# A change to a kernel

A Trainium2 kernel in Tile for eight cores. Each change is traced through the code before it is run; then its result is given, and at the end why.

## The inputs

From the reference program:

~~~python
kernel_name = 'mk_prb_d1_jaxref_r8_4b669b'
~~~

The reference program's inputs, by name, type and shape, before any split over the cores:

~~~text
L0_attn_x: bfloat16 [16, 512, 128]
L0_attn_W_qkv: bfloat16 [128, 3072]
L0_attn_b_qkv: bfloat16 [3072]
L0_attn_W_out: bfloat16 [1024, 128]
L0_attn_b_out: bfloat16 [128]
L0_ffn_wqkv: bfloat16 [2, 128, 1536]
L0_ffn_q_scale: bfloat16 [2, 64]
L0_ffn_k_scale: bfloat16 [2, 64]
L0_ffn_wo: bfloat16 [2, 512, 128]
L0_ffn_ln_g: bfloat16 [2, 128]
L0_ffn_ln_b: bfloat16 [2, 128]
L0_ffn_w1: bfloat16 [2, 128, 682]
L0_ffn_b1: bfloat16 [2, 682]
L0_ffn_w2: bfloat16 [2, 341, 128]
L0_ffn_b2: bfloat16 [2, 128]
~~~

## The kernel

This version passes the check below.

~~~python
import numpy as np
import ml_dtypes
import concourse.bass as bass
from concourse import mybir
BF = mybir.dt.bfloat16
F32 = mybir.dt.float32
ACT = mybir.ActivationFunctionType
ALU = mybir.AluOpType
def input_shard_spec():
    return {"L0_attn_x": (("core_a", "core_b", "hbm"), None, None)}
def _tables():
    D, n, win = 64, 512, 64
    half = np.arange(0, D, 2, dtype=np.float64)
    inv = 1.0 / 10000.0 ** (half / D)
    t = np.arange(n, dtype=np.float64)
    fr = t[:, None] * inv[None, :]
    fr = np.concatenate([fr, fr], -1)
    base = (half + 0.4 * D) / (1.4 * D)
    sc = base[None, :] ** ((t - n // 2) / float(win // 2))[:, None]
    sc = np.concatenate([sc, sc], -1)
    sign = np.where(np.arange(D) < D // 2, -1.0, 1.0)[None, :]
    cos, sin = np.cos(fr), np.sin(fr) * sign
    tabs = [cos * sc, sin * sc, cos / sc, sin / sc]
    out = np.stack([np.concatenate([a.T, a.T], 0) for a in tabs], 1)
    return np.ascontiguousarray(out.astype(np.float32)).astype(ml_dtypes.bfloat16)
def _consts():
    ident = np.eye(128)
    cent = np.eye(128) - 1.0 / 128
    mean = np.full((128, 128), 1.0 / 128)
    sel = np.zeros((128, 4, 128))
    for hp in range(4):
        sel[:64, hp, 2 * hp] = 1
        sel[64:, hp, 2 * hp + 1] = 1
    lm = np.zeros((128, 8, 64))
    p, q = np.arange(128)[:, None], np.arange(64)[None, :]
    bad = np.where(p < 64, q > p, q < p - 64)
    lm[:] = np.where(bad, -30000.0, 0.0)[:, None, :]
    lm[:64, 0, :] = -30000.0
    out = np.concatenate([ident, cent, mean, sel.reshape(128, 512), lm.reshape(128, 512)], 1)
    return np.ascontiguousarray(out.astype(np.float32)).astype(ml_dtypes.bfloat16)
def kernel(tc, ins, outs):
    nc = tc.nc
    V, A, G, P, S = nc.vector, nc.scalar, nc.gpsimd, nc.tensor, nc.sync
    x_d = ins["L0_attn_x"]
    out_d = outs[0]
    tab_d = nc.inline_tensor(_tables(), name="rot_tables")
    con_d = nc.inline_tensor(_consts(), name="consts")
    from contextlib import ExitStack
    with ExitStack() as es:
        es.enter_context(nc.allow_non_contiguous_dma("layouts"))
        es.enter_context(nc.allow_low_precision("bf16"))
        cp = es.enter_context(tc.tile_pool(name="const", bufs=1))
        wk = es.enter_context(tc.tile_pool(name="work", bufs=2))
        ps = es.enter_context(tc.tile_pool(name="psum", bufs=1, space=bass.MemoryType.PSUM))
        dp = es.enter_context(tc.tile_pool(name="dram", bufs=1, space=bass.MemoryType.DRAM))
        def ct(shape, name, dt=BF):
            return cp.tile(shape, dt, name=name)
        x_sb = ct([128, 8, 128], "x_sb")
        con = ct([128, 11 * 128], "con")
        ident, cent, meanm = con[:, 0:128], con[:, 128:256], con[:, 256:384]
        sel = con[:, 384:896].rearrange("p (h m) -> p h m", h=4)
        lmask = con[:, 896:1408]
        wf = [ct([128, 1536], f"wqkv{l}") for l in range(2)]
        wqkv = ct([128, 3072], "wqkv_m")
        scr = ct([4, 4, 32], "scr")
        tab = wk.tile([128, 4, 512], BF, name="tab", tag="oT", bufs=2)
        vrow = ct([23, 128], "vrow")
        b1r = ct([2, 682], "b1r")
        wo = [ct([128, 4, 128], f"wo{l}") for l in range(2)]
        w1 = [ct([128, 682], f"w1_{l}") for l in range(2)]
        FB = [(0, 114), (114, 114), (228, 113)]
        w2 = [ct([114, 3, 128], f"w2_{l}") for l in range(2)]
        wout = ct([128, 8, 128], "wout")
        def load_x(b):
            S.dma_start(out=x_sb[:, 4 * b:4 * b + 4, :], in_=x_d[b, :, :].rearrange("(p k) c -> p k c", k=4))
        def load_ffn(l):
            S.dma_start(out=wo[l][:], in_=ins["L0_ffn_wo"][l, :, :].rearrange("(h p) c -> p h c", p=128))
            S.dma_start(out=w1[l][:], in_=ins["L0_ffn_w1"][l, :, :])
            S.dma_start(out=w2[l][:, 0:2, :], in_=ins["L0_ffn_w2"][l, 0:228, :].rearrange("(j p) c -> p j c", p=114))
            S.dma_start(out=w2[l][0:113, 2, :], in_=ins["L0_ffn_w2"][l, 228:341, :])
        G.dma_start(out=vrow[0:8, :], in_=ins["L0_attn_b_qkv"][0:1024].rearrange("(h p) -> h p", p=128))
        G.dma_start(out=vrow[8:16, :], in_=ins["L0_attn_b_qkv"][2048:3072].rearrange("(h p) -> h p", p=128))
        G.dma_start(out=vrow[16:17, :], in_=ins["L0_attn_b_out"][:].rearrange("(o p) -> o p", o=1))
        G.dma_start(out=vrow[17:19, :], in_=ins["L0_ffn_ln_g"][:, :])
        G.dma_start(out=vrow[19:21, :], in_=ins["L0_ffn_ln_b"][:, :])
        G.dma_start(out=vrow[21:23, :], in_=ins["L0_ffn_b2"][:, :])
        load_x(0)
        S.dma_start(out=con[:, 0:128], in_=con_d[:, 0:128])
        load_x(1)
        S.dma_start(out=scr[0:2, 0:2, :], in_=ins["L0_ffn_q_scale"][:, :].rearrange("l (t d) -> l t d", t=2))
        S.dma_start(out=scr[2:4, 0:2, :], in_=ins["L0_ffn_k_scale"][:, :].rearrange("l (t d) -> l t d", t=2))
        S.dma_start(out=wf[0][:], in_=ins["L0_ffn_wqkv"][0, :, :])
        S.dma_start(out=tab[:], in_=tab_d[:, :, :])
        S.dma_start(out=wqkv[:, 0:2048], in_=ins["L0_attn_W_qkv"][:, 0:2048])
        S.dma_start(out=wqkv[:, 2048:], in_=ins["L0_attn_W_qkv"][:, 2048:])
        S.dma_start(out=con[:, 128:], in_=con_d[:, 128:])
        load_ffn(0)
        S.dma_start(out=b1r[:], in_=ins["L0_ffn_b1"][:, :])
        S.dma_start(out=wf[1][:], in_=ins["L0_ffn_wqkv"][1, :, :])
        S.dma_start(out=wout[:], in_=ins["L0_attn_W_out"][:, :].rearrange("(h p) c -> p h c", p=128))
        load_ffn(1)
        eps = ct([128, 1], "eps", F32)
        V.memset(eps[:], 1e-5)
        def prep_scales():
            rep = ct([4, 2, 2, 2, 32], "screp")
            for hf in range(2):
                V.tensor_copy(out=rep[:, 0, hf, :, :], in_=scr[:, 0:2, :])
                V.tensor_copy(out=rep[:, 1, hf, 0, :], in_=scr[:, 1, :])
                V.tensor_copy(out=rep[:, 1, hf, 1, :], in_=scr[:, 0, :])
            sp_ = ps.tile([128, 2, 4], F32, name="scp", tag="m", bufs=4)
            for q in range(2):
                P.matmul(sp_[:, q, :], rep[:, q, :, :, :].rearrange("p h t d -> p (h t d)"), ident[0:4, 0:4],
                         start=True, stop=True)
            V.tensor_copy(out=scf[:], in_=sp_[:])
            prep_tab(0)
        scf = ct([128, 2, 4], "scf", F32)
        def prep_tab(l):
            t = ct([128, 4, 512], f"ltab{l}")
            for i in range(4):
                col = 2 * (i // 2) + l
                V.tensor_scalar(out=t[:, i, :], in0=tab[:, i, :], scalar1=scf[:, i % 2, col:col + 1], scalar2=None, op0=ALU.mult)
            ltab.append(t)
        ltab = []
        wrot = []
        def prep_wrot(l, eng):
            wr = ct([128, 1024], f"wrot{l}")
            sv = wf[l][:, 0:1024].rearrange("p (h t d) -> p h t d", t=2, d=32)
            dv = wr[:, :].rearrange("p (h t d) -> p h t d", t=2, d=32)
            eng.tensor_copy(out=dv[:, :, 0, :], in_=sv[:, :, 1, :])
            eng.tensor_copy(out=dv[:, :, 1, :], in_=sv[:, :, 0, :])
            wrot.append(wr)
        fvec = ct([128, 23], "fvec", F32)
        vecb = ct([128, 23], "vecb")
        obias = ct([128, 1], "obias", F32)
        b1f = [ct([114, 6], f"b1f{l}", F32) for l in range(2)]
        def prep_vecs():
            vp = ps.tile([128, 24], BF, name="vecp", tag="m", bufs=4)
            P.transpose(vp[:, 0:23], vrow[:, :], ident[0:23, 0:23])
            V.tensor_copy(out=fvec[:, :], in_=vp[:, 0:23])
            V.tensor_copy(out=vecb[:], in_=vp[:, 0:23])
        def prep_mlp(l):
            bp1 = ps.tile([114, 6, 2], F32, name="b1p", tag="m", bufs=4)
            for j, (o, n) in enumerate(FB):
                for g in range(2):
                    c = slice(g * 341 + o, g * 341 + o + n)
                    P.matmul(bp1[0:n, 2 * j + g, 0:1], w1[l][:, c], vecb[:, 19 + l:20 + l], start=True, stop=False)
                    P.matmul(bp1[0:n, 2 * j + g, 0:1], b1r[:, c], ident[0:2, l:l + 1], start=False, stop=True)
            V.tensor_copy(out=b1f[l][:, 0:4], in_=bp1[:, 0:4, 0])
            V.tensor_copy(out=b1f[l][0:113, 4:6], in_=bp1[0:113, 4:6, 0])
            V.tensor_scalar(out=w1[l][:], in0=w1[l][:], scalar1=fvec[:, 17 + l:18 + l], scalar2=None, op0=ALU.mult)
        def prep_out():
            bp = ps.tile([128, 1], F32, name="bp", tag="m", bufs=4)
            for hp in range(8):
                P.matmul(bp[:], wout[:, hp, :], vecb[:, 8 + hp:9 + hp], start=(hp == 0), stop=(hp == 7))
            V.tensor_scalar(out=obias[:], in0=bp[:], scalar1=fvec[:, 16:17], scalar2=fvec[:, 22:23], op0=ALU.add, op1=ALU.add)
        xnT = ct([128, 2, 512], "xnT")
        xT = [xnT, ct([128, 2, 512], "xT1", F32)]
        hT = ct([128, 2, 516], "hT")
        st = ct([128, 8, 6], "st", F32)
        mv = ct([128, 8, 2], "mv", F32)
        rs = ct([128, 8], "rs", F32)
        xn = wk.tile([128, 8, 128], BF, name="xn", tag="otm", bufs=2)
        A.preload_act_table_set("natural_log_exp_and_others")
        G.memset(hT[64:128, :, 0:1], 0.0)
        for b in range(2):
            sl = slice(4 * b, 4 * b + 4)
            for k in range(4 * b, 4 * b + 4):
                V.bn_stats(out=st[:, k, :], in_=x_sb[:, k, :])
                V.bn_aggr(out=mv[:, k, :], in_=st[:, k, :])
            A.activation(out=rs[:, sl], in_=mv[:, sl, 1], func=ACT.Ln, bias=eps[:])
            A.activation(out=rs[:, sl], in_=rs[:, sl], func=ACT.Exp, scale=-0.5)
            tp = ps.tile([128, 512], BF, name="tp", tag=f"f{b}", bufs=2)
            for k in range(4 * b, 4 * b + 4):
                V.tensor_scalar(out=xn[:, k, :], in0=x_sb[:, k, :], scalar1=mv[:, k, 0:1], scalar2=rs[:, k:k + 1],
                                op0=ALU.subtract, op1=ALU.mult)
                P.transpose(tp[:, (k % 4) * 128:(k % 4 + 1) * 128], xn[:, k, :], ident)
            tv = tp[:].rearrange("c (k p) -> c p k", k=4)
            V.tensor_copy(out=hT[0:64, b, 0:512].rearrange("c (p k) -> c p k", k=4), in_=tv[0:64])
            V.tensor_copy(out=hT[64:128, b, 1:513].rearrange("c (p k) -> c p k", k=4), in_=tv[64:128])
            A.copy(out=xnT[:, b, :].rearrange("c (p k) -> c p k", k=4), in_=tv)
        prep_scales()
        prep_wrot(0, G)
        prep_vecs()
        va_l = [ct([128, 4, 8, 65], f"va_l{b}") for b in range(2)]
        va_m = [ct([128, 4, 8, 65], f"va_m{i}") for i in range(2)]
        for t in va_l + va_m:
            G.memset(t[:, :, :, 64:65], 1.0)
        va_s = [ct([128, 4, 520], f"va_s{b}") for b in range(2)]
        for t in va_s:
            G.memset(t[0:64, 0, :], 0.0)
        qk = [[ct([128, 576], f"qk{b}_{j}") for j in range(8)] for b in range(2)]
        for b in range(2):
            for j in range(4, 8):
                G.memset(qk[b][j][:, 0:64], 0.0)
        rdr = [[[dp.tile([8, 512], BF, name=f"rdr{l}{b}{g}") for g in range(2)] for b in range(2)] for l in range(2)]
        cnt = [0]
        cur = [0]
        def f_tile(shape, name, dt=F32):
            return ps.tile(shape, dt, name=name, tag=f"f{cur[0]}", bufs=2)
        def m_tile(shape, name, dt=F32):
            return ps.tile(shape, dt, name=name, tag="m", bufs=4)
        def s_tile(name):
            return ps.tile([128, 512], F32, name=name, tag="m", bufs=4)
        nosync = mybir.DependencyInfo(mybir.DependencyClass.NoSync, mybir.DependencyReason.DATA)
        fence = {"since": [], "last": None}
        def actx(*a, **k):
            ins = A.activation(*a, **k).ins
            if fence["last"] is not None:
                tc.add_manual_dep(ins, fence["last"], nosync, reason="act table order")
            fence["since"].append(ins.name)
            return ins
        def gelu_begin():
            fence["block"] = []
        def gelu(**k):
            ins = A.activation(func=ACT.Gelu, **k).ins
            for nm in (fence["since"] if not fence["block"] else fence["block"][-1:]):
                tc.add_manual_dep(ins, nm, nosync, reason="act table order")
            fence["block"].append(ins.name)
        def gelu_end():
            pre = A.preload_act_table_set("natural_log_exp_and_others").ins
            tc.add_manual_dep(pre, fence["block"][-1], nosync, reason="act table order")
            fence["last"] = pre.name
            fence["since"] = []
        hT1 = ct([128, 2, 512], "hT1")
        G.memset(hT1[64:128, :, 0:1], 0.0)
        fin = []
        mine = [ct([128, 512], f"mine{b}") for b in range(2)]
        every = [dp.tile([128, 8, 512], BF, name="every0"), ct([128, 8, 512], "every1")]
        FBN = FB
        def ffn_attn(l, b, hin, xin):
            def rot_tile(j):
                pa = f_tile([128, 512], "pa")
                P.matmul(pa[:], wf[l][:, j * 128:(j + 1) * 128], hin[:, b, 0:512], start=True, stop=True)
                pb = f_tile([128, 512], "pb")
                P.matmul(pb[:], wrot[l][:, j * 128:(j + 1) * 128], hin[:, b, 0:512], start=True, stop=True)
                sq = wk.tile([128, 512], BF, name=f"sq{b}", bufs=5)
                actx(out=sq[:], in_=pa[:], func=ACT.Square)
                ti = 0 if j < 4 else 2
                t1 = wk.tile([128, 512], BF, name="t1", bufs=3)
                t2 = wk.tile([128, 512], BF, name="t2", bufs=3)
                V.tensor_tensor(out=t1[:], in0=pa[:], in1=ltab[l][:, ti, :], op=ALU.mult)
                V.tensor_tensor(out=t2[:], in0=pb[:], in1=ltab[l][:, ti + 1, :], op=ALU.mult)
                t3 = qk[b][j][:, 0:512] if j < 4 else qk[b][j][:, 64:576]
                G.tensor_tensor(out=t3, in0=t1[:], in1=t2[:], op=ALU.add)
                return sq, t3
            def norm_chain(g, sqs):
                ss = f_tile([128, 512], "ss")
                for i in range(4):
                    P.matmul(ss[:], sel[:, i, :], sqs[i][:], start=(i == 0), stop=(i == 3))
                ssc = wk.tile([8, 512], F32, name="ssc", bufs=2)
                V.tensor_scalar(out=ssc[:], in0=ss[0:8, :], scalar1=1e-24, scalar2=None, op0=ALU.max)
                actx(out=ssc[:], in_=ssc[:], func=ACT.Ln)
                rr = wk.tile([8, 512], BF, name="rr", bufs=2)
                actx(out=rr[:], in_=ssc[:], func=ACT.Exp, scale=-0.5)
                dr = rdr[l][b][g]
                S.dma_start(out=dr[:, :], in_=rr[:])
                rb = wk.tile([128, 4, 512], BF, name="rb", bufs=2)
                for hf in range(2):
                    src = dr[:, :].rearrange("(j t) n -> t j n", t=2)[hf:hf + 1, :, :]
                    S.dma_start(out=rb[hf * 64:(hf + 1) * 64, :, :], in_=src.to_broadcast([64, 4, 512]))
                return rb
            def apply_norm(rb, trs):
                for i in range(4):
                    V.tensor_tensor(out=trs[i], in0=trs[i], in1=rb[:, i, :], op=ALU.mult)
            def scores(hp):
                pt = wk.tile([128, 2, 512], BF, name="ptl", bufs=2)
                sp = [f_tile([128, 512], f"sl{i}") for i in range(2)]
                for i in range(2):
                    P.matmul(sp[i][:], ident, lmask, start=True, stop=False)
                for w in range(8):
                    for i in range(2):
                        pr = slice(i * 64, (i + 1) * 64)
                        P.matmul(sp[i][:, w * 64:(w + 1) * 64], qk[b][4 + hp][pr, w * 64:w * 64 + 128],
                                 qk[b][hp][pr, w * 64:(w + 1) * 64], start=False, stop=(w == 7))
                for i in range(2):
                    actx(out=pt[:, i, :], in_=sp[i][:], func=ACT.Exp, scale=8.0)
                return pt[:].rearrange("p i (w q) -> p i w q", q=64)
            def values(hp, pv):
                for i in range(2):
                    h = 2 * hp + i
                    op = f_tile([128, 4, 65], "opl")
                    for m in range(4):
                        vv = va_s[b][:, m, h * 65:(h + 1) * 65]
                        P.matmul(op[0:64, m, :], pv[:, i, 2 * m, :], vv, start=True, stop=True)
                        P.matmul(op[64:128, m, :], pv[:, i, 2 * m + 1, :], va_l[b][:, m, h, :], start=True, stop=True)
                    rl = wk.tile([128, 4], F32, name="rl", bufs=4)
                    V.reciprocal(out=rl[:], in_=op[:, :, 64])
                    V.tensor_tensor(out=otok[:, :, h, :], in0=op[:, :, 0:64],
                                    in1=rl[:].unsqueeze(2).to_broadcast([128, 4, 64]), op=ALU.mult)
            rbs, trs = [], []
            for g in range(2):
                sqs = []
                trs.append([])
                for j in (2 * g, 2 * g + 4, 2 * g + 1, 2 * g + 5):
                    sq, t3 = rot_tile(j)
                    sqs.append(sq)
                    trs[g].append(t3)
                    yield 1.3
                rbs.append(norm_chain(g, sqs))
                if g == 0:
                    for k in range(4):
                        vp = f_tile([128, 512], "vp")
                        P.matmul(vp[:], hin[:, b, k * 128:(k + 1) * 128], wf[l][:, 1024:1536], start=True, stop=True)
                        actx(out=va_l[b][:, k, :, 0:64], in_=vp[:].rearrange("p (h d) -> p h d", d=64), func=ACT.Copy)
                        if k % 2:
                            yield 0.8
                    vflat = va_l[b][:].rearrange("p k h d -> p k (h d)")
                    S.dma_start(out=va_s[b][0:64, 1:4, :], in_=vflat[64:128, 0:3, :])
                    S.dma_start(out=va_s[b][64:128, :, :], in_=vflat[0:64, :, :])
            apply_norm(rbs[0], trs[0])
            yield 1.0
            otok = wk.tile([128, 4, 8, 64], BF, name="otok", bufs=2)
            p0 = scores(0)
            yield 1.2
            p1 = scores(1)
            yield 1.2
            apply_norm(rbs[1], trs[1])
            values(0, p0)
            yield 1.2
            p2 = scores(2)
            yield 1.2
            values(1, p1)
            yield 1.0
            p3 = scores(3)
            yield 1.2
            values(2, p2)
            yield 1.0
            values(3, p3)
            yield 1.0
            oT = wk.tile([128, 4, 512], BF, name="oT", tag="oT", bufs=2)
            for qb in range(0, 4, 2):
                tp = f_tile([128, 4, 2, 128], "tpl", BF)
                for q2 in range(2):
                    for hp in range(4):
                        P.transpose(tp[:, hp, q2, :], otok[:, qb + q2, 2 * hp:2 * hp + 2, :].rearrange("p h d -> p (h d)"), ident)
                V.tensor_copy(out=oT[:, :, qb * 128:(qb + 2) * 128], in_=tp[:].rearrange("p h q t -> p h (q t)"))
            yield 1.5
            wp = f_tile([128, 512], "wp")
            for hp in range(4):
                P.matmul(wp[:], wo[l][:, hp, :], oT[:, hp, :], start=(hp == 0), stop=(hp == 3))
            x1 = wk.tile([128, 512], F32, name="x1", bufs=2)
            V.tensor_tensor(out=x1[:], in0=wp[:], in1=xin[:, b, :], op=ALU.add)
            h2 = wk.tile([128, 512], BF, name="h2", bufs=2)
            G.memset(h2[64:128, 0:1], 0.0)
            V.tensor_copy(out=h2[0:64, :], in_=x1[0:64, :])
            V.tensor_copy(out=h2[64:128, 1:512], in_=x1[64:128, 0:511])
            hc = f_tile([128, 512], "hc")
            P.matmul(hc[:], cent, h2[:], start=True, stop=True)
            sq2 = wk.tile([128, 512], BF, name="sq2", bufs=2)
            actx(out=sq2[:], in_=hc[:], func=ACT.Square)
            vr = f_tile([128, 512], "vr")
            P.matmul(vr[:], meanm, sq2[:], start=True, stop=True)
            lr = wk.tile([128, 512], F32, name="lr", bufs=1)
            actx(out=lr[:], in_=vr[:], func=ACT.Ln, bias=eps[:])
            actx(out=lr[:], in_=lr[:], func=ACT.Exp, scale=-0.5)
            hn = wk.tile([128, 512], BF, name="hn", bufs=2)
            V.tensor_tensor(out=hn[:], in0=hc[:], in1=lr[:], op=ALU.mult)
            state[(l, b)] = (x1, hn)
            yield 4.0
        state = {}
        def mlp_stage(l, b):
            x1, hn = state[(l, b)]
            act = wk.tile([114, 3, 512], BF, name="act", bufs=2)
            for j, (o, n) in enumerate(FB):
                gp = f_tile([128, 512], "gp")
                P.matmul(gp[0:n, :], w1[l][:, 341 + o:341 + o + n], hn[:], start=True, stop=True)
                ge = wk.tile([128, 512], BF, name="ge", bufs=3)
                gelu(out=ge[0:n, :], in_=gp[0:n, :], bias=b1f[l][0:n, 2 * j + 1:2 * j + 2])
                ap_ = f_tile([128, 512], "ap_")
                P.matmul(ap_[0:n, :], w1[l][:, o:o + n], hn[:], start=True, stop=True)
                V.scalar_tensor_tensor(out=act[0:n, j, :], in0=ap_[0:n, :], scalar=b1f[l][0:n, 2 * j:2 * j + 1],
                                       in1=ge[0:n, :], op0=ALU.add, op1=ALU.mult)
            return act
        def mlp_out(l, b, act):
            x1, hn = state[(l, b)]
            if l == 0:
                yp = f_tile([128, 512], "yp")
                for j, (o, n) in enumerate(FB):
                    P.matmul(yp[:], w2[l][0:n, j, :], act[0:n, j, :], start=(j == 0), stop=(j == 2))
                V.scalar_tensor_tensor(out=xT[1][:, b, :], in0=yp[:], scalar=fvec[:, 21:22], in1=x1[:],
                                       op0=ALU.add, op1=ALU.add)
                V.tensor_copy(out=hT1[0:64, b, :], in_=xT[1][0:64, b, :])
                G.tensor_copy(out=hT1[64:128, b, 1:512], in_=xT[1][64:128, b, 0:511])
            else:
                xb = wk.tile([128, 512], BF, name="xb", bufs=2)
                V.tensor_scalar(out=xb[:], in0=x1[:], scalar1=obias[:], scalar2=None, op0=ALU.add)
                fin.append((b, xb, act))
        def finish(b, xb, act):
            cur[0] = b
            yp = f_tile([128, 4, 128], "yfin")
            for k in range(4):
                P.matmul(yp[:, k, :], xb[:, k::4], ident, start=True, stop=False)
                for j, (o, n) in enumerate(FB):
                    P.matmul(yp[:, k, :], act[0:n, j, k::4], w2[1][0:n, j, :], start=False, stop=(j == 2))
            V.tensor_tensor(out=mine[b][:].rearrange("p (k c) -> p k c", k=4), in0=yp[:], in1=ypart[:, 4 * b:4 * b + 4, :], op=ALU.add)
        def ffn(b):
            for l in range(2):
                yield from ffn_attn(l, b, hT if l == 0 else hT1, xT[l])
                gelu_begin()
                act = mlp_stage(l, b)
                gelu_end()
                mlp_out(l, b, act)
                yield 4.0
        ypart = ct([128, 8, 128], "ypart", F32)
        SOFF = {0: 0, 1: 512, 3: 896, 2: 1024}
        def mha():
            otms = {}
            def vproj(u):
                b, hh = divmod(u, 2)
                for k in range(4):
                    vp = m_tile([128, 512], "vpm")
                    P.matmul(vp[:], xnT[:, b, k * 128:(k + 1) * 128], wqkv[:, 2048 + hh * 512:2048 + (hh + 1) * 512],
                             start=True, stop=True)
                    actx(out=va_m[u % 2][:, k, :, 0:64], in_=vp[:].rearrange("p (h d) -> p h d", d=64), func=ACT.Copy)
                    if k % 2:
                        yield 1.0
            def proj(n):
                b, hp = divmod(n, 8)
                qp = m_tile([128, 512], "qp")
                P.matmul(qp[:], wqkv[:, hp * 128:(hp + 1) * 128], xnT[:, b, :], start=True, stop=True)
                qs = wk.tile([128, 512], BF, name="qs", bufs=3)
                V.tensor_scalar(out=qs[:], in0=qp[:], scalar1=fvec[:, hp:hp + 1], scalar2=None, op0=ALU.add)
                kp = m_tile([128, 512], "kp")
                P.matmul(kp[:], wqkv[:, 1024 + hp * 128:1024 + (hp + 1) * 128], xnT[:, b, :], start=True, stop=True)
                ks = wk.tile([128, 512], BF, name="ks", bufs=3)
                if hp % 2:
                    actx(out=ks[:], in_=kp[:], func=ACT.Copy)
                else:
                    V.tensor_copy(out=ks[:], in_=kp[:])
                return qs, ks
            def values(n, pt):
                u = n // 4
                if u not in otms:
                    otms[u] = wk.tile([128, 4, 8, 64], BF, name="otm", tag="otm", bufs=2)
                for i in range(2):
                    h = 2 * (n % 4) + i
                    op = m_tile([128, 4, 65], "opm")
                    for qb in range(4):
                        for kb in range(qb + 1):
                            o = SOFF[kb] + (qb - kb) * 128
                            P.matmul(op[:, qb, :], pt[:, i, o:o + 128], va_m[u % 2][:, kb, h, :], start=(kb == 0), stop=(kb == qb))
                    rl = wk.tile([128, 4], F32, name="rlm", bufs=4)
                    V.reciprocal(out=rl[:], in_=op[:, :, 64])
                    V.tensor_tensor(out=otms[u][:, :, h, :], in0=op[:, :, 0:64],
                                    in1=rl[:].unsqueeze(2).to_broadcast([128, 4, 64]), op=ALU.mult)
            def outproj(u):
                b, hh = divmod(u, 2)
                otm = otms[u]
                oT = wk.tile([128, 4, 512], BF, name="oTm", bufs=1)
                for qb in range(0, 4, 2):
                    tp = m_tile([128, 4, 2, 128], "tpm", BF)
                    for q2 in range(2):
                        for hp in range(4):
                            P.transpose(tp[:, hp, q2, :], otm[:, qb + q2, 2 * hp:2 * hp + 2, :].rearrange("p h d -> p (h d)"), ident)
                    V.tensor_copy(out=oT[:, :, qb * 128:(qb + 2) * 128], in_=tp[:].rearrange("p h q t -> p h (q t)"))
                    yield 0.9
                yp = m_tile([128, 4, 128], "ym")
                for k in range(4):
                    for hp in range(4):
                        P.matmul(yp[:, k, :], oT[:, hp, k::4], wout[:, 4 * hh + hp, :], start=(hp == 0), stop=(hp == 3))
                prev = x_sb[:, 4 * b:4 * b + 4, :] if hh == 0 else ypart[:, 4 * b:4 * b + 4, :]
                V.tensor_tensor(out=ypart[:, 4 * b:4 * b + 4, :], in0=yp[:], in1=prev, op=ALU.add)
                yield 0.5
            qk_next = proj(0)
            yield 0.8
            yield from vproj(0)
            pt_prev = None
            for n in range(16):
                qs, ks = qk_next
                pt = wk.tile([128, 2, 1280], BF, name="ptm", bufs=2)
                for u in range(3):
                    kbs = [(0, 0, 512)] if u == 0 else [(1, 0, 384), (3, 384, 128)] if u == 1 else [(2, 0, 256)]
                    w = 256 if u == 2 else 512
                    sp = [s_tile(f"sm{i}") for i in range(2)]
                    for kb, off, m in kbs:
                        for i in range(2):
                            pr = slice(i * 64, (i + 1) * 64)
                            P.matmul(sp[i][:, off:off + m], ks[pr, kb * 128:(kb + 1) * 128], qs[pr, kb * 128:512],
                                     start=True, stop=True)
                    for i in range(2):
                        actx(out=pt[:, i, u * 512:u * 512 + w], in_=sp[i][:, 0:w], func=ACT.Exp, scale=0.125)
                    for kb, off, m in kbs:
                        dv = pt[:, :, u * 512 + off:u * 512 + off + 128]
                        G.affine_select(out=dv, in_=dv, pattern=[[0, 2], [1, 128]], compare_op=ALU.is_ge,
                                        fill=0.0, base=0, channel_multiplier=-1)
                    if u == 0 and n < 15:
                        qk_next = proj(n + 1)
                    yield 1.1
                if pt_prev is not None:
                    values(n - 1, pt_prev)
                    yield 1.3
                pt_prev = pt
                if n == 0:
                    prep_tab(1)
                    prep_mlp(0)
                    prep_wrot(1, G)
                if n == 2:
                    prep_mlp(1)
                    prep_out()
                if n % 4 == 0 and n:
                    yield from outproj(n // 4 - 1)
                if n % 4 == 2 and n < 14:
                    yield from vproj(n // 4 + 1)
            values(15, pt_prev)
            yield 1.0
            yield from outproj(3)
        def weave(*gens):
            live = [[t0, g, sc, i] for i, (g, t0, sc) in enumerate(gens)]
            while live:
                e = min(live, key=lambda e: e[0])
                cur[0] = e[3]
                try:
                    e[0] += next(e[1]) * e[2]
                except StopIteration:
                    live.remove(e)
        weave((ffn(0), 0.0, 1.0), (ffn(1), 10.0, 1.0), (mha(), 0.0, 0.8))
        for a in fin:
            finish(*a)
        with tc.collective(replica_groups=[list(range(8))], shared_outs=[e[:] for e in every], sems=2) as cc:
            for b in range(2):
                cc.remote_dma_broadcast_einops(every[b][:], mine[b][:], remote_sem=cc.sems[b], repeat="R p f -> S p R f")
            for b in range(2):
                cc.wait_inc(cc.sems[b], 16, acquire=[every[b][:]])
                for r4 in range(2):
                    S.dma_start(out=out_d[b + 8 * r4:b + 8 * r4 + 7:2, :, :].rearrange("r (p k) c -> p r (k c)", k=4),
                                in_=every[b][:, 4 * r4:4 * r4 + 4, :])
~~~

## The check

Each version is built for the chip and then run in the instruction-level simulator with its race detector on. The run must end, and the outputs must be finite and agree with the reference within bounds. A version can fail by a data race, a semaphore race, a deadlock, NaN or inf, wrong values, a read of memory that it has not written, or a refusal by the build. The simulator fills memory that was never written with NaN and refuses most reads of bytes that still belong to an earlier tile. Tile gives a tile its slot at its first write; tiles of one tag take their slots in the order in which the code first writes them, while other ready work may be reordered; a deadlock over slots is found when the kernel is built.

## Change 1, to the kernel above

~~~diff
--- before.py
+++ after.py
@@ -247,7 +247,7 @@
                 ss = f_tile([128, 512], "ss")
                 for i in range(4):
                     P.matmul(ss[:], sel[:, i, :], sqs[i][:], start=(i == 0), stop=(i == 3))
-                ssc = wk.tile([8, 512], F32, name="ssc", bufs=2)
+                ssc = wk.tile([8, 512], F32, name="ssc", bufs=1)
                 V.tensor_scalar(out=ssc[:], in0=ss[0:8, :], scalar1=1e-24, scalar2=None, op0=ALU.max)
                 actx(out=ssc[:], in_=ssc[:], func=ACT.Ln)
                 rr = wk.tile([8, 512], BF, name="rr", bufs=2)
@@ -263,7 +263,7 @@
                 for i in range(4):
                     V.tensor_tensor(out=trs[i], in0=trs[i], in1=rb[:, i, :], op=ALU.mult)
             def scores(hp):
-                pt = wk.tile([128, 2, 512], BF, name="ptl", bufs=2)
+                pt = wk.tile([128, 2, 512], BF, name="ptl", tag=f"ptl{b}", bufs=2)
                 sp = [f_tile([128, 512], f"sl{i}") for i in range(2)]
                 for i in range(2):
                     P.matmul(sp[i][:], ident, lmask, start=True, stop=False)
@@ -340,7 +340,7 @@
                 P.matmul(wp[:], wo[l][:, hp, :], oT[:, hp, :], start=(hp == 0), stop=(hp == 3))
             x1 = wk.tile([128, 512], F32, name="x1", bufs=2)
             V.tensor_tensor(out=x1[:], in0=wp[:], in1=xin[:, b, :], op=ALU.add)
-            h2 = wk.tile([128, 512], BF, name="h2", bufs=2)
+            h2 = wk.tile([128, 512], BF, name="h2", tag="h2", bufs=2)
             G.memset(h2[64:128, 0:1], 0.0)
             V.tensor_copy(out=h2[0:64, :], in_=x1[0:64, :])
             V.tensor_copy(out=h2[64:128, 1:512], in_=x1[64:128, 0:511])
@@ -382,7 +382,7 @@
                 V.tensor_copy(out=hT1[0:64, b, :], in_=xT[1][0:64, b, :])
                 G.tensor_copy(out=hT1[64:128, b, 1:512], in_=xT[1][64:128, b, 0:511])
             else:
-                xb = wk.tile([128, 512], BF, name="xb", bufs=2)
+                xb = wk.tile([128, 512], BF, name="xb", tag="h2", bufs=2)
                 V.tensor_scalar(out=xb[:], in0=x1[:], scalar1=obias[:], scalar2=None, op0=ALU.add)
                 fin.append((b, xb, act))
         def finish(b, xb, act):
@@ -393,14 +393,33 @@
                 for j, (o, n) in enumerate(FB):
                     P.matmul(yp[:, k, :], act[0:n, j, k::4], w2[1][0:n, j, :], start=False, stop=(j == 2))
             V.tensor_tensor(out=mine[b][:].rearrange("p (k c) -> p k c", k=4), in0=yp[:], in1=ypart[:, 4 * b:4 * b + 4, :], op=ALU.add)
-        def ffn(b):
+        def ffn_pair(skew):
             for l in range(2):
-                yield from ffn_attn(l, b, hT if l == 0 else hT1, xT[l])
+                gs = [[skew * b, ffn_attn(l, b, hT if l == 0 else hT1, xT[l]), b] for b in range(2)]
+                t = 0.0
+                while gs:
+                    e = min(gs, key=lambda e: e[0])
+                    cur[0] = e[2]
+                    try:
+                        e[0] += next(e[1])
+                    except StopIteration:
+                        gs.remove(e)
+                        continue
+                    nt = min([e[0] for e in gs])
+                    if nt > t:
+                        yield nt - t
+                        t = nt
+                yield 2.0
                 gelu_begin()
-                act = mlp_stage(l, b)
+                acts = []
+                for b in range(2):
+                    cur[0] = b
+                    acts.append(mlp_stage(l, b))
                 gelu_end()
-                mlp_out(l, b, act)
-                yield 4.0
+                for b in range(2):
+                    cur[0] = b
+                    mlp_out(l, b, acts[b])
+                yield 2.0
         ypart = ct([128, 8, 128], "ypart", F32)
         SOFF = {0: 0, 1: 512, 3: 896, 2: 1024}
         def mha():
@@ -513,7 +532,7 @@
                     e[0] += next(e[1]) * e[2]
                 except StopIteration:
                     live.remove(e)
-        weave((ffn(0), 0.0, 1.0), (ffn(1), 10.0, 1.0), (mha(), 0.0, 0.8))
+        weave((ffn_pair(4.0), 0.0, 1.0), (mha(), 0.0, 0.72))
         for a in fin:
             finish(*a)
         with tc.collective(replica_groups=[list(range(8))], shared_outs=[e[:] for e in every], sems=2) as cc:
~~~

### Trace

1. The hunks in order.
- `ssc` goes from `bufs=2` to `bufs=1` ([8,512] F32, 2048 B per partition).
- `ptl` gets `tag=f"ptl{b}"`: two tags of two slots, 2048 B each.
- `h2` gets `tag="h2"`, still two slots of 1024 B.
- `xb` moves into that tag.
- `ffn(b)` becomes `ffn_pair(skew)`. It interleaves both `ffn_attn` generators of a layer, then runs both MLPs inside one `gelu_begin`/`gelu_end`.
- The weave goes from three generators to two, with mha scale 0.72 and skew 4.0.

2. Space. `ptl` grows by 2×2048 = 4096 B. `ssc` gives back 2048 B and `xb`'s old two slots 2×1024 = 2048 B. The net is zero. PSUM still has f0 and f1 with two banks each and m with four, eight in all.

3. Does `cur[0]` still name the right PSUM tag? The weave sets it to 0 for the pair and 1 for mha. mha uses `m_tile` and `s_tile` and the PSUM tiles of `prep_mlp` and `prep_out`, whose tag is "m". In the pair, `cur[0] = e[2]` stands directly before `next(e[1])`, and `cur[0] = b` precedes `mlp_stage` and `mlp_out`. Every resume after `yield nt - t` passes one of these before an `f_tile`. The generators bind `b` and `l` as arguments at the call, so no late binding occurs.

4. Emission times of `ffn_attn` for b=0, from its yields:
- rot tiles at 0, 1.3, 2.6, 3.9
- `norm_chain(0)` at 5.2; rest of the values projection at 6.0
- g=1 rot tiles at 6.8, 8.1, 9.4, 10.7
- `norm_chain(1)` and `apply_norm(rbs[0])` at 12.0
- scores 0 at 13.0, scores 1 at 14.2
- `apply_norm(rbs[1])` and values 0 at 15.4, scores 2 at 16.6, values 1 at 17.8, scores 3 at 18.8, values 2 at 20.0, values 3 at 21.0
- transposes at 22.0, tail at 23.5, end at 27.5

b=1 is the same plus 4.0.

5. `ptl`. Per b: p0, p1, then values(0) reads p0 before scores(2) writes p2, and values(1) reads p1 before p3. Two slots suffice per b. With a shared tag, b1's p0 at 17.0 would have competed with b0's live p1 and p2; the split tag removes that contention.

6. `rb` keeps `bufs=2` while the skew shrinks, so does it run out? First writes are: rb(b0,g0) at 5.2, rb(b1,g0) at 9.2, rb(b0,g1) at 12.0, rb(b1,g1) at 16.0. At 12.0 both slots are held: `apply_norm(rbs[0], trs[0])` for b0 is emitted just after `norm_chain(1)` in the same chunk, and b1's comes at 16.0.

So the DMA into rb(b0,g1) asks for a slot whose last reader is emitted after it. Does that reader depend on the DMA? It reads rb(b0,g0) and the g=0 `trs` (qk j = 0, 4, 1, 5), all produced earlier. Nothing in it needs rb(b0,g1), the g=1 `rr` or the g=1 `ss`. Slots go by first write and other ready work may be reordered, so the four Vector multiplies can be scheduled while the DMA waits. The slot then frees and the DMA follows. No cycle forms.

7. Next, rb(b1,g1) at 16.0: rb(b0,g1) was last read by `apply_norm(rbs[1])` emitted at 15.4, so a slot frees through already emitted work. At layer 1 all four are released and the pattern repeats. The tight point costs time but closes.

8. `ssc` with one slot. Its writer is `V.tensor_scalar`, then Ln in place, then Exp into `rr`, all in one `norm_chain` chunk. The next `ssc` (b1,g0 at 9.2) waits only on that Exp, which was emitted earlier. `rr` has two slots and is freed by its DMA to `rdr[l][b][g]`, a distinct DRAM tile per use.

9. Other tags under the skew.
- `sq{b}` has five slots per b; four are freed by `ss`.
- `t1` and `t2` are consumed in their chunk.
- `otok`: b0 at 15.4 and b1 at 19.4, two slots, read at 22.0 and 26.0.
- `oT` shares its tag with `tab`. `tab`'s last reader is `prep_tab(1)`, emitted after mha's n=0, at (0.8+2.0+3.3)×0.72 ≈ 4.4, well before oT at 22.0.
- `x1` and `hn`: two live per layer, last read in `mlp_out` and `mlp_stage` before layer 1 writes again.
- `lr` with one slot is consumed in its chunk.

10. `h2` and `xb`. The first writes are h2(0,0), h2(0,1), h2(1,0), h2(1,1), xb0, xb1. Each h2 dies at the `hc` matmul, and the xb writes come in `mlp_out(1, b)` after that. Shapes and dtype agree. Both xb tiles live to `finish`, and no later h2 follows.

11. `act` and `ge`. `act` has two slots: act(0,0) and act(0,1) are read by `yp` in `mlp_out(0, b)`. act(1,0) and act(1,1) are then held until `finish`, and no fifth is asked for. `ge` has three slots and six uses per block, each freed by its `scalar_tensor_tensor`. That op needs `ap_` in f{b}, where `gp` and `ap_` take the two banks and are freed by gelu and Vector. No later gelu is needed for an earlier one to finish.

12. The table fence. `mlp_stage` is not a generator, so no `actx` is emitted between `gelu_begin` and `gelu_end`. The first gelu depends on every name in `fence["since"]`; the five later ones chain; the preload depends on the last; later `actx` depend on the preload. Could an `actx` in `since` need something emitted after the block? The `hn` chains of both b were emitted at 23.5 and 27.5. mha's Exp calls need `ptm` slots released by values(n-2), emitted earlier, and its m banks are read in their own chunk. The edges all point forward.

13. Producers before readers. `prep_mlp(0)`, `prep_tab(1)` and `prep_wrot(1, G)` are emitted near 4.4, before the layer 0 MLP at about 33 and layer 1. `prep_mlp(1)` and `prep_out` follow at n=2, long before layer 1's MLP, so `b1f[1]` and `obias` are written before use. `hT1[:, b]` is written in `mlp_out(0, b)`, its column 0 on 64:128 by the memset. `fin` receives b=0, then b=1, and `ypart` is complete after the weave.

14. Loop ending. A finished generator is removed, `continue` returns to `while gs`, and `min` is never taken of an empty list.

15. Weighing. No operand, bank or semaphore use is new; only emission order, slots and the table fences move. The riskiest access is the rb(b0,g1) DMA, which waits on a reader emitted after it. It is closed by `apply_norm(rbs[0], trs[0])` needing nothing from that DMA. The remaining doubt is whether the builder accepts that reordering. The forecast is a pass.

Verdict before the run: it passes the check (chance of passing: 83 in 100).

### Result

The version passed the check.

## Why change 1 passed

A near version deadlocked:

~~~text
concourse.bass_interp.DeadlockException: Deadlock detected!
Tile h2_2802 (needed by I-2803, InstMemset from kernel.py::344) is waiting for a slot of tag 'h2' (without tag= or offset=, a tile's tag is its name) of pool 'work' (bufs=2); all of that tag's slots are held by h2_1378, h2_1536.
Tile ptl_1057 (needed by I-1078, InstActivation from kernel.py::207) is waiting for a slot of tag 'ptl' (without tag= or offset=, a tile's tag is its name) of pool 'work' (bufs=2); all of that tag's slots are held by ptl_951, ptl_975.
[cut]
~~~

From that version to this one:

~~~diff
--- before.py
+++ after.py
@@ -248,5 +248,5 @@
                 for i in range(4):
                     P.matmul(ss[:], sel[:, i, :], sqs[i][:], start=(i == 0), stop=(i == 3))
-                ssc = wk.tile([8, 512], F32, name="ssc", bufs=2)
+                ssc = wk.tile([8, 512], F32, name="ssc", bufs=1)
                 V.tensor_scalar(out=ssc[:], in0=ss[0:8, :], scalar1=1e-24, scalar2=None, op0=ALU.max)
                 actx(out=ssc[:], in_=ssc[:], func=ACT.Ln)
@@ -264,5 +264,5 @@
                     V.tensor_tensor(out=trs[i], in0=trs[i], in1=rb[:, i, :], op=ALU.mult)
             def scores(hp):
-                pt = wk.tile([128, 2, 512], BF, name="ptl", bufs=2)
+                pt = wk.tile([128, 2, 512], BF, name="ptl", tag=f"ptl{b}", bufs=2)
                 sp = [f_tile([128, 512], f"sl{i}") for i in range(2)]
                 for i in range(2):
@@ -341,5 +341,5 @@
             x1 = wk.tile([128, 512], F32, name="x1", bufs=2)
             V.tensor_tensor(out=x1[:], in0=wp[:], in1=xin[:, b, :], op=ALU.add)
-            h2 = wk.tile([128, 512], BF, name="h2", bufs=2)
+            h2 = wk.tile([128, 512], BF, name="h2", tag="h2", bufs=2)
             G.memset(h2[64:128, 0:1], 0.0)
             V.tensor_copy(out=h2[0:64, :], in_=x1[0:64, :])
@@ -383,5 +383,5 @@
                 G.tensor_copy(out=hT1[64:128, b, 1:512], in_=xT[1][64:128, b, 0:511])
             else:
-                xb = wk.tile([128, 512], BF, name="xb", bufs=2)
+                xb = wk.tile([128, 512], BF, name="xb", tag="h2", bufs=2)
                 V.tensor_scalar(out=xb[:], in0=x1[:], scalar1=obias[:], scalar2=None, op0=ALU.add)
                 fin.append((b, xb, act))
~~~

The riskiest place is the `ptl` slots now that both `ffn_attn` generators interleave. `tag=f"ptl{b}"` gives each b two slots. There, p2 waits for `values(0, p0)` and p3 for `values(1, p1)`, and each is written earlier than the score call that needs the slot.

The near version shared one two-slot tag, and its message says `ptl_1057` waits while `ptl_951` and `ptl_975` hold both slots. By emission times the first writes run: b0 p0, p1, p2 (16.6), b1 p0 (17.0), b1 p1 (18.2), b0 p3 (18.8). The waiting tile is then b1 p1, held off by b0 p2 and b1 p0. The ids fit: `I-1078` is 21 after `ptl_1057`, as two `sl` tiles and 18 matmuls come between, so one `scores` call takes 23 ids. The held tiles lie 24 apart, which is b0's `scores(2)` and then b1's `otok`.

- b0 p2 is freed by b0's `values(2, p2)`, whose `opl` needs an f0 bank.
- Both f0 banks are taken first by `scores(3)`, whose Exp must write b0 p3.
- b0 p3 queues behind b1 p1 in the tag, so b0 p2 keeps its slot.
- b1 p0 is freed by b1's `values(0, p0)`, whose `opl` needs an f1 bank. Both f1 banks are taken first by b1's `scores(1)`, whose Exp must write b1 p1, the waiting tile. Neither slot can come free, and the cycle is closed.

The `h2_2802` line is likely downstream: the layer 0 `h2` slots never come free. The deciding rule, that a tag's slots go out in first-write order, is stated with the check. The message shows the held slots. The `ssc` and `xb` edits offset the extra 4096 B; whether they were needed is not run.

On a chip. No chip run of this version is shown, and a pass in the simulator leaves that open.

The trace in hindsight. The forecast was right. Step 5 decided it: two slots per b suffice because `values` of the older tile is written before the next score call. It says b1's p0 "would have competed" under a shared tag. That holds, but it did not follow the competition to the cycle through b0's `opl` banks and p3 and through b1's `opl` banks and p1.

Step 15 named the `rb` DMA as riskiest, whereas the near run stuck at `ptl`. Recounted emission times, the zero net space, and the `rb`, `act` and `ge` counts all agree.

The pass settles the doubt left in step 15, that Tile lets `apply_norm(rbs[0], trs[0])` run while the `rb` DMA written ahead of it waits for its slot.

To carry over. When two generators that share a slot tag are interleaved more tightly, list the tag's first writes in emission order. For each tile that waits, follow the releaser of every held slot through PSUM banks too, to see whether each one depends on the waiting tile or on a tile queued later in the same tag.
